# A change to a kernel

A Trainium2 kernel in raw Bass. Each change is traced through the code before it is run; then its result is given, and at the end why.

## The inputs

The reference program's inputs, by name, type and shape:

~~~text
x: float32 [100000, 96]
src: int32 [50000]
dst: int32 [50000]
edge_attr_32: float32 [50000, 32]
edge_attr_96: float32 [50000, 96]
L0_gnn_mW1: float32 [128, 96]
L0_gnn_mb1: float32 [96]
L0_gnn_mW2: float32 [96, 96]
L0_gnn_mb2: float32 [96]
L0_gnn_gW1: float32 [128, 96]
L0_gnn_gb1: float32 [96]
L0_gnn_gW2: float32 [96, 1]
L0_gnn_gb2: float32 [1]
L0_gnn_uW1: float32 [192, 96]
L0_gnn_ub1: float32 [96]
L0_gnn_uW2: float32 [96, 96]
L0_gnn_ub2: float32 [96]
L0_gnn_ln_g: float32 [96]
L0_gnn_ln_b: float32 [96]
L1_gnn_Wm1: float32 [192, 96]
L1_gnn_bm1: float32 [96]
L1_gnn_Wm2: float32 [96, 96]
L1_gnn_bm2: float32 [96]
L1_gnn_Wu1: float32 [192, 96]
L1_gnn_bu1: float32 [96]
L1_gnn_Wu2: float32 [96, 96]
L1_gnn_bu2: float32 [96]
L2_gnn_W: float32 [96, 96]
L2_gnn_b: float32 [96]
L3_gnn_W0: float32 [96, 96]
L3_gnn_b0: float32 [96]
L3_gnn_W1: float32 [96, 96]
L3_gnn_b1: float32 [96]
L3_gnn_W2: float32 [96, 96]
L3_gnn_b2: float32 [96]
~~~

## The kernel

This version passes the check below. Parts that the changes do not touch are left out, as marked.

~~~python
from contextlib import ExitStack
import concourse.bass as bass
from concourse import mybir
F32 = mybir.dt.float32
F16 = mybir.dt.float16
I32 = mybir.dt.int32
ALU = mybir.AluOpType
ACT = mybir.ActivationFunctionType
P = 128
D = 96
DA = 32
N = 100000
E = 50000
G = 4
GE = G * P
EG = 98
ET = EG * G
E_PAD = EG * GE
NG = (N + GE - 1) // GE
UNROLL = 6
GI = 2
HI, LO = 98, 1024
# ... lines 23 to 25 left out
GUESS = float(0x5F1FFFF9)
NEWTON = 2.38924456
SCALE = 0.703952253
CUBE = (-3 / 8 * SCALE ** 5, 10 / 8 * SCALE ** 3, -15 / 8 * SCALE)
ROOT = 12
# ... lines 31 to 33 left out
    def __init__(self, sem, base=0):
        self.sem, self.base = sem, base
def need(eng, count, value):
    sem, base = (count.sem, count.base) if isinstance(count, Count) else (count, 0)
    if not isinstance(value, int) or value > 0:
        eng.wait_ge(sem, value + base)
class Group:
    def __init__(self, turn, c):
        self.turn, self.c = turn, c
        self.j = c if turn is None else turn * UNROLL + c
    def shift(self, by):
        return Group(self.turn, self.c + by)
    def at(self, slots):
        return self.c % slots
# ... lines 48 to 57 left out
def pipelined(eng, n, stages):
    most = max(stage[1] for stage in stages)
    last = max([n + most] + [stage[2] for stage in stages if len(stage) > 2])
    first = (most + 2 * UNROLL - 1) // UNROLL * UNROLL
    turns = (n - 1 - first) // UNROLL
    def step(g):
        for stage, lag, *always in stages:
            if g.turn is not None or (always and g.c < always[0]) or (not always and 0 <= g.c - lag < n):
                stage(g.shift(-lag))
    for i in range(first):
        step(Group(None, i))
    with eng.Fori(0, turns) as turn:
        for c in range(UNROLL):
            step(Group(turn, first + c))
    for i in range(first + turns * UNROLL, last):
        step(Group(None, i))
def build(nc, a, out):
    with ExitStack() as ctx:
        def sb(name, shape, dt=F32):
            return ctx.enter_context(nc.sbuf_tensor(name, shape, dt))
        def sem(name):
            return ctx.enter_context(nc.semaphore(name))
        def dram(name, shape, dt=F32):
# ... lines 81 to 84 left out
        t1 = dram("t1", (E_PAD + N, D))
        t2 = dram("t2", (E_PAD + N + E_PAD, D))
# ... lines 87 to 89 left out
        before = sb("before", [HI, HI])
# ... lines 91 to 100 left out
        wm1 = sb("wm1", [D, 2, D])
# ... lines 102 to 106 left out
        bias = sb("bias", [D, 5])
        rows = sb("rows", [P, 5, D])
# ... lines 109 to 122 left out
        row_dst = sb("row_dst", [P, ET])
        row_src3 = sb("row_src3", [P, ET])
        row_srcc = sb("row_srcc", [P, ET])
# ... lines 126 to 132 stand in the diff
        home = sb("home", [HI, LO])
        has = sb("has", [HI, LO])
        off = sb("off", [HI, 1])
        info = sb("info", [HI, LO, 2])
        idx = sb("idx", [P, 6, 2, G], I32)
        idx_out = sb("idx_out", [P, 3, G], I32)
# ... lines 139 to 144 stand in the diff
        mv = sb("mv", [P, 3, 3, G, 2])
        var = sb("var", [P, 3 * G])
# ... lines 147 to 152 left out
        rstd = sb("rstd", [P, 3, 3, G])
        nmr = sb("nmr", [P, 3, 3, G])
# ... lines 155 to 161 stand in the diff
        v1 = g1
        gate = sb("gate", [P, 2, 2, G])
# ... lines 164 to 168 left out
        dst_row = sb("dst_row", [P, 3, GE + 1], I32)
        drop = sb("drop", [P, 3, G, D])
# ... lines 171 to 176 stand in the diff
        blk = xn[0:LB, 0:4, :, :].rearrange("p s c d -> p (s c d)").rearrange("p (k b e) -> p k b e", k=3, b=4)
        xo = sb("xo", [P, 3, G, D])
        oo = sb("oo", [P, 3, G, D])
        bank = [ctx.enter_context(nc.psum_tensor(f"bank{i}", [P, 512], F32)) for i in range(8)]
# ... lines 181 to 194 left out
        table_step = sem("table_step")
# ... lines 196 to 199 left out
        nd_made = sem("nd_made")
        ns_made = sem("ns_made")
        dve_turn = sem("dve_turn")
# ... lines 203 to 205 left out
        def Phase(tag, n, counts, slots, own=(), after=None):
            made = {}
            for name in counts:
                made[name] = Count(sem(f"{tag}_{name}")) if after is None else \
                    Count(after[name].sem, after[name].base + after["n"] * after["counts"][name])
            for name, (many, dmas) in slots.items():
                made[name] = []
                for s in range(many):
                    if after is None:
                        made[name].append(Count(sem(f"{tag}_{name}{s}")))
                        continue
                    extra = 16 if name == "attr" and s == (EG - 1) % many else 0
                    last = after[name][s]
                    base = last.base + ended(after["n"], many, s, after["slots"][name][1]) + extra
                    made[name].append(Count(last.sem, base))
            for name in own:
# ... lines 222 to 228 stand in the diff
                   dict(xs=(6, G), xd=(6, G), attr=(3, 1), dst=(3, 1), x_out=(3, 1)), ["root0"])
        e1 = Phase("edge", EG, dict(e0["counts"], msg=1, upd=1, xb=0), e0["slots"], ["root1"], after=e0)
        e0["root"], e1["root"] = e0["root0"], e1["root1"]
# ... lines 232 to 253 left out
        def _(sp):
# ... lines 255 to 287 left out
            for k, name in enumerate(("L0_gnn_ln_g", "L0_gnn_ln_b", "L3_gnn_b0", "L3_gnn_b1", "L3_gnn_b2")):
                load(rows[:, k, :], a[name].partition_broadcast(P))
            sp.wait_ge(weights_in, 16 * n_weights[0])
# ... lines 291 to 297 stand in the diff
                need(sp, dn["upd"], 7 * (g.j - 5))
                sp.sem_inc(sp_turn, 1)
                need(sp, dn["xb"], g.j - 5)
                sp.sem_inc(sp_turn, 1)
                sp.dma_start(xd[:, g.at(6), :, :], node_view(a["x"], node_start(g.j))).then_inc(dn["x_in"][g.at(6)].sem, 16)
            def dense_store_x1(g):
                need(sp, dn["upd"], 7 * (g.j + 1))
                if is_last_group(g, NG):
                    before = g.shift(-1)
                    need(sp, dn["x1_out"][before.at(6)], landed(before, 6))
                sp.sem_inc(sp_turn, 1)
                sp.dma_start(node_view(t1, node_start(g.j) + E_PAD), xn[:, g.at(6), :, :])\
                    .then_inc(dn["x1_out"][g.at(6)].sem, 16)
            def dense_store_x2(g):
                need(sp, dn["fin"], g.j + 1)
                sp.sem_inc(sp_turn, 1)
# ... lines 314 to 317 left out
                    need(sp, dn["o_out"][before.at(3)], landed(before, 3))
                sp.sem_inc(sp_turn, 1)
# ... lines 320 to 326 stand in the diff
                def edge_load(g):
                    s = g.at(3)
                    if ph is e0:
                        need(sp, ph["tr"], g.j - 2)
                        sp.sem_inc(sp_turn, 1)
                    else:
                        need(sp, ph["msg"], g.j - 2)
                        sp.sem_inc(sp_turn, 1)
                    need(sp, ph["same"], 2 * (g.j - 2))
                    sp.sem_inc(sp_turn, 1)
                    first = g.j * GE
                    if is_last_group(g, EG):
                        full = (E - first) // P
                        rest = E - first - full * P
                        sp.dma_start(into[:, s, 0:full, :], attr[first:first + full * P, :]
                                     .rearrange("(c p) d -> p c d", p=P)).then_inc(ph["attr"][s].sem, 16)
                        sp.dma_start(into[0:rest, s, full, :], attr[E - rest:E, :]).then_inc(ph["attr"][s].sem, 16)
                    else:
                        sp.dma_start(into[:, s, :, :], edge_view(attr, first)).then_inc(ph["attr"][s].sem, 16)
                    sp.dma_start(dst_row[:, s, :], dstp[bass.ds(first, GE + 1)].partition_broadcast(P))\
                        .then_inc(ph["dst"][s].sem, 16)
                def edge_store(g):
                    need(sp, ph["upd"], last * (g.j + 1))
                    sp.sem_inc(sp_turn, 1)
# ... lines 351 to 357 stand in the diff
                    source = e1 if k == 0 else conv[0]
                    for s in range(3):
                        need(sp, source["x_out"][s], ended(EG, 3, s))
                if k == 0:
                    need(sp, e1["upd"], EG)
                def conv_load(g):
                    need(sp, ph["same"], 2 * (g.j - 2))
                    if k in (0, 3):
                        sp.sem_inc(sp_turn, 1)
                        need(sp, ph["upd"], 2 * (g.j - 5))
                    sp.sem_inc(sp_turn, 1)
                    sp.dma_start(dst_row[:, g.at(3), :], dstp[bass.ds(g.j * GE, GE + 1)].partition_broadcast(P))\
                        .then_inc(ph["dst"][g.at(3)].sem, 16)
                    if k in (0, 3):
                        first = g.j * GE + (E_PAD + N if k == 3 else 0)
                        sp.dma_start(xd[:, g.at(6), :, :], edge_view(t2, first)).then_inc(ph["res"][g.at(6)].sem, 16)
                def conv_store(g):
                    need(sp, ph["upd"], 2 * (g.j + 1))
                    sp.sem_inc(sp_turn, 1)
# ... lines 377 to 388 left out
        def _(pool):
# ... lines 390 to 394 left out
            nc.gpsimd.affine_select(out=before[:], in_=before[:], compare_op=ALU.is_ge, fill=1.0, base=0,
                                    pattern=[[-1, HI]], channel_multiplier=1).then_inc(consts, 1)
            nc.gpsimd.iota(iota_lo_i[:], pattern=[[1, LO]], base=0, channel_multiplier=0).then_inc(consts, 1)
            nc.gpsimd.iota(iota_hi_i[:], pattern=[[1, P]], base=0, channel_multiplier=0).then_inc(consts, 1)
            nc.gpsimd.iota(home_i[:], pattern=[[1, LO]], base=E_PAD, channel_multiplier=LO).then_inc(consts, 1)
            def gather(into, table, indices, done):
# ... lines 401 to 412 stand in the diff
            def info_gather(g):
                need(pool, dn["kept"], g.j - 2)
                need(pool, dn["idx"], g.j + 1)
                pool.sem_inc(pool_turn, 1)
                for which in range(2):
                    for c in range(GI):
                        gather(got[:, g.at(3), which, c, :], info_d[:, :], idx[:, g.at(6), which, c:c + 1],
                               dn["got"][g.at(3)])
            def wide(row):
                return row.unsqueeze(1).broadcast_to([P, G, D])
            def dense_xb(g):
                need(pool, dn["x_in"][g.at(6)], landed(g, 6))
                need(pool, dn["upd"], 7 * (g.j - 2))
                pool.sem_inc(pool_turn, 1)
                nc.gpsimd.tensor_tensor(xb[:, g.at(3), :, :], xd[:, g.at(6), :, :], wide(rows[:, 1, :]), ALU.add)\
                    .then_inc(dn["xb"].sem, 1)
            def dense_oo(g):
                need(pool, dn["fin"], g.j + 1)
                need(pool, dn["o_out"][g.at(3)], freed(g, 3))
# ... lines 432 to 438 stand in the diff
                        need(pool, dn["x1_out"][s], ended(NG, 6, s))
                    for s in range(3):
                        need(pool, e0["x_out"][s], ended(EG, 3, s))
                else:
                    need(pool, dn["upd"], 7 * NG)
                    need(pool, dn["fin"], NG)
                    for s in range(6):
                        need(pool, dn["x1_out"][s], ended(NG, 6, s))
                def edge_gather(g):
                    need(pool, ph["norm"], g.j - 5)
# ... lines 449 to 453 left out
                    pool.sem_inc(pool_turn, 1)
# ... lines 455 to 458 left out
                def edge_xb(g):
                    need(pool, ph["xd"][g.at(6)], landed(g, 6, G))
                    need(pool, ph["upd"], 5 * (g.j - 5))
# ... lines 462 to 468 stand in the diff
                    if k == 0:
                        need(pool, dn["x2_out"][s], ended(NG, 3, s))
# ... lines 471 to 478 left out
                def conv_gather(g):
                    need(pool, ph["h"], g.j - 5)
                    need(pool, ph["idx"], g.j + 1)
                    pool.sem_inc(pool_turn, 1)
                    for c in range(G):
                        gather(xs[:, g.at(6), c, :], t[:, :], idx[:, g.at(6), 0, c:c + 1], ph["xs"][g.at(6)])
                def scatter(g):
                    need(pool, ph["upd"], 2 * (g.j + 1))
                    pool.sem_inc(pool_turn, 1)
# ... lines 488 to 492 left out
                def conv_root(g):
# ... lines 494 to 498 left out
                    pool.sem_inc(pool_turn, 1)
                    nc.gpsimd.tensor_tensor(rstd[:, g.at(3), 0, :], mve[:, g.at(3), :],
# ... lines 501 to 509 stand in the diff
            def normed(into, x, b, q):
                for c in range(G):
                    ins = nc.scalar.activation(into[:, c, :], x[:, c, :], ACT.Relu, bias=nmr[:, b, q, c:c + 1],
                                               scale=rstd[:, b, q, c:c + 1])
                return ins
            def norm1(g):
                need(act, dn["root"], ROOT * (g.j + 1))
# ... lines 517 to 525 stand in the diff
                nc.scalar.activation(hdT[:, g.at(2), :], bank[0][0:D, :], ACT.Copy).then_inc(dn["r1"].sem, 1)
            def gelu1(g):
                need(act, dn["z1"], g.j + 1)
                need(act, dn["u1"], g.j - 1)
                nc.scalar.activation(u1[0:D, g.at(2), :], bank[1][0:D, :], ACT.Gelu, bias=bias[:, 2:3])\
                    .then_inc(dn["g1"].sem, 1)
            def evac2(g):
                need(act, dn["t2"], g.j + 1)
                need(act, dn["z2"], g.j - 1)
                nc.scalar.activation(hsT[0:D, g.at(2), :], bank[3][0:D, :], ACT.Copy).then_inc(dn["r2"].sem, 1)
            def relu2(g):
                need(act, dn["z2"], g.j + 1)
                need(act, dn["u2"], g.j - 1)
# ... lines 539 to 545 stand in the diff
                    b = g.shift(2).at(3)
                    need(act, ph["root"], ROOT * (g.j + 2 + 1))
# ... lines 548 to 551 left out
                    normed(hd[:, g.at(6), :, :], xd[:, g.at(6), :, :], b, 1).then_inc(ph["norm"].sem, 1)
                def evac(g):
# ... lines 554 to 561 stand in the diff
                    if first:
                        nc.scalar.activation(m1[0:D, g.at(2), :], bank[2][0:D, :], ACT.Gelu, bias=bias[:, 0:1])
# ... lines 564 to 568 left out
                def message(g):
# ... lines 570 to 578 left out
                    for c in range(G):
                        ins = nc.scalar.activation(msg[:, g.at(2), c, 0:D], mg[:, c, 0:D], ACT.Copy,
                                                   scale=gate[:, g.at(2), 1, c:c + 1])
                    ins.then_inc(ph["msg"].sem, 1)
                def update_act(g):
                    need(act, ph["z"], g.j + 1)
# ... lines 585 to 591 stand in the diff
                    need(act, ph["seg"], g.j - 1)
                    if k == 0:
                        need(act, ph["nmr"], g.j + 1)
                        normed(msg[:, g.at(2), :, 0:D], xs[:, g.at(6), :, :], b, 0).then_inc(ph["h"].sem, 1)
# ... lines 596 to 600 left out
                    for c in range(G):
                        if k == 1:
                            ins = nc.scalar.activation(msg[:, g.at(2), c, 0:D], xs[:, g.at(6), c, :], ACT.Relu,
                                                       bias=scaled[:, b, 1, c:c + 1], scale=scaled[:, b, 0, c:c + 1])
                        else:
                            ins = nc.scalar.activation(msg[:, g.at(2), c, 0:D], xs[:, g.at(6), c, :], ACT.Relu,
                                                       scale=now[:, g.at(6), 0, c:c + 1])
# ... lines 608 to 612 left out
        def _(pe):
# ... lines 614 to 622 left out
            def count(g):
# ... lines 624 to 632 left out
            pe.wait_ge(table_step, 2)
            nc.tensor.matmul(bank[5][0:HI, 0:1], before[:], cum[:, LO - 1:LO], start=True, stop=True)\
                .then_inc(offs, 1)
            def products(into, w, x, done):
                nc.tensor.matmul(into, w, x, start=True, stop=True).then_inc(done.sem, 1)
            def tr1(g):
# ... lines 639 to 642 left out
                ins.then_inc(dn["t1"].sem, 1)
            def z1(g):
                need(pe, dn["r1"], g.j + 1)
                need(pe, dn["g1"], g.j)
                products(bank[1][0:D, :], uw1[:, 0, :], hdT[:, g.at(2), :], dn["z1"])
            def out1(g):
                need(pe, dn["g1"], g.j + 1)
                need(pe, dn["upd"], 7 * (g.j - 2) + 1)
                for c in range(G):
                    ins = nc.tensor.matmul(tok(bank[2 + 4 * g.at(2)])[:, c, :], u1[:, g.at(2), c * P:(c + 1) * P],
                                           uw2[:], start=True, stop=True)
                ins.then_inc(dn["u1"].sem, 1)
            def tr2(g):
# ... lines 656 to 659 left out
                ins.then_inc(dn["t2"].sem, 1)
            def z2(g):
# ... lines 662 to 664 left out
            def out2(g):
# ... lines 666 to 669 left out
                                           wu2[:], start=True, stop=True)
                ins.then_inc(dn["u2"].sem, 1)
# ... lines 672 to 678 stand in the diff
                def tr(g):
                    w = P if first else D
# ... lines 681 to 688 left out
                    ins.then_inc(ph["tr"].sem, 1)
                def hid(g):
                    need(pe, ph["trr"], g.j + 1)
                    need(pe, ph["act"], g.j)
                    if first:
                        nc.tensor.matmul(bank[2][0:D, :], mw1[:], hsT[:, g.at(2), :], start=True, stop=True)
# ... lines 695 to 701 stand in the diff
                    need(pe, ph["msg"], 3 * g.j if first else g.j)
                    mg = tok(bank[4], D + 1)
# ... lines 704 to 710 left out
                def seg(g):
# ... lines 712 to 717 left out
                    ins.then_inc(ph["seg"].sem, 1)
                def upd_z(g):
# ... lines 720 to 726 stand in the diff
                    need(pe, ph["g"], g.j + 1)
                    need(pe, ph["upd"], 5 * (g.j - 1) + 1 if first else g.j)
                    for c in range(G):
                        ins = nc.tensor.matmul(tok(bank[7])[:, c, :], u1[:, g.at(2), c * P:(c + 1) * P],
# ... lines 731 to 737 stand in the diff
            for k, ph in enumerate(conv):
                m = D + 1 if k == 0 else D
                def seg(g):
# ... lines 741 to 746 left out
                    ins.then_inc(ph["seg"].sem, 1)
# ... lines 748 to 757 left out
        def _(dve):
# ... lines 759 to 802 left out
            def one_hot(g):
                need(dve, counted, g.j - 1)
                dve.sem_inc(dve_turn, 1)
# ... lines 806 to 811 left out
            dve.wait_ge(counted, ET)
# ... lines 813 to 816 left out
            nc.vector.memset(has[:], 1.0).then_inc(table_step, 1)
            dve.wait_ge(table_step, 1)
            nc.vector.tensor_tensor_scan(cum[:], has[:], degi[:], 0.0, ALU.mult, ALU.add).then_inc(table_step, 1)
            dve.wait_ge(offs, 1)
            nc.vector.tensor_copy(off[:], bank[5][0:HI, 0:1])
            nc.vector.tensor_scalar(has[:], degi[:], 0.0, None, ALU.is_gt).then_inc(table_step, 1)
            dve.wait_ge(table_step, 3)
            nc.vector.tensor_scalar(cum[:], cum[:], off[:, 0:1], -1.0, ALU.add, ALU.add).then_inc(table_step, 1)
            dve.wait_ge(table_step, 4)
            nc.vector.tensor_tensor(cum[:], cum[:], home[:], ALU.subtract).then_inc(table_step, 1)
            dve.wait_ge(table_step, 5)
# ... lines 828 to 833 stand in the diff
                for c in range(G):
                    ins = nc.vector.bn_stats(stats[:, q, c, :], x[:, c, :])
                ins.then_inc(step.sem, 1)
                need(dve, step, at + 1)
                dve.sem_inc(dve_turn, 1)
                for c in range(G):
                    ins = nc.vector.bn_aggr(into[:, c, :], stats[:, q, c, :])
                ins.then_inc(step.sem, 1)
                need(dve, step, at + 2)
                dve.sem_inc(dve_turn, 1)
            def roots_of(ph, readers):
                def roots(g):
# ... lines 846 to 849 left out
                    v.tensor_scalar(var[:], mv[:, b, :, :, 1].rearrange("p q c -> p (q c)"), EPS, None, ALU.add)\
                        .then_inc(ph["root"].sem, 1)
                    need(dve, ph["root"], at + 1)
                    v.tensor_single_scalar(half[:], var[:].bitcast(I32), 1, ALU.arith_shift_right)\
                        .then_inc(ph["root"].sem, 1)
                    need(dve, ph["root"], at + 2)
                    v.tensor_scalar(guess[:].bitcast(I32), half[:], -1.0, GUESS, ALU.mult, ALU.add)\
                        .then_inc(ph["root"].sem, 1)
                    need(dve, ph["root"], at + 3)
                    v.tensor_tensor(sq[:, 0, :], guess[:], guess[:], ALU.mult).then_inc(ph["root"].sem, 1)
                    need(dve, ph["root"], at + 4)
                    v.tensor_tensor(res[:, 0, :], sq[:, 0, :], var[:], ALU.mult).then_inc(ph["root"].sem, 1)
                    need(dve, ph["root"], at + 5)
                    v.scalar_tensor_tensor(out=root1[:], in0=res[:, 0, :], scalar=-NEWTON, in1=guess[:],
                                           op0=ALU.add, op1=ALU.mult).then_inc(ph["root"].sem, 1)
                    need(dve, ph["root"], at + 6)
                    v.tensor_tensor(sq[:, 1, :], root1[:], root1[:], ALU.mult).then_inc(ph["root"].sem, 1)
                    need(dve, ph["root"], at + 7)
                    v.tensor_tensor(res[:, 1, :], sq[:, 1, :], var[:], ALU.mult).then_inc(ph["root"].sem, 1)
                    need(dve, ph["root"], at + 8)
                    v.tensor_scalar(sq[:, 0, :], res[:, 1, :], CUBE[0], CUBE[1], ALU.mult, ALU.add)\
                        .then_inc(ph["root"].sem, 1)
                    need(dve, ph["root"], at + 9)
                    v.tensor_tensor(sq[:, 1, :], sq[:, 0, :], res[:, 1, :], ALU.mult).then_inc(ph["root"].sem, 1)
                    need(dve, ph["root"], at + 10)
                    r = rstd[:, b, :, :].rearrange("p q c -> p (q c)")
                    v.scalar_tensor_tensor(out=r, in0=sq[:, 1, :], scalar=CUBE[2], in1=root1[:],
                                           op0=ALU.add, op1=ALU.mult).then_inc(ph["root"].sem, 1)
                    need(dve, ph["root"], at + 11)
                    v.scalar_tensor_tensor(out=nmr[:, b, :, :].rearrange("p q c -> p (q c)"),
                                           in0=mv[:, b, :, :, 0].rearrange("p q c -> p (q c)"), scalar=-1.0, in1=r,
                                           op0=ALU.mult, op1=ALU.mult).then_inc(ph["root"].sem, 1)
                return roots
            def wide(row):
                return row.unsqueeze(1).broadcast_to([P, G, D])
            def dense_moments(g):
                need(dve, dn["x_in"][g.at(6)], landed(g, 6))
                dve.sem_inc(dve_turn, 1)
                moments(xd[:, g.at(6), :, :], mv[:, g.at(3), 0, :, :], 0, dn["mom"], 2 * g.j)
            def update_y(ph, g, hd_slot, u_bank, per, b, q):
                nc.vector.tensor_tensor(y[:, g.at(2), :, :], hd[:, hd_slot, :, :], tok(u_bank), ALU.add)\
                    .then_inc(ph["upd"].sem, 1)
                need(dve, ph["upd"], per * g.j + 1)
                moments(y[:, g.at(2), :, :], mv[:, b, q, :, :], q, ph["upd"], per * g.j + 1)
            def update_x(ph, g, lag, per, q, into, shifted):
                b = g.shift(lag).at(3)
                need(dve, ph["root"], ROOT * (g.j + lag + 1))
                dve.sem_inc(dve_turn, 1)
                for c in range(G):
                    ins = nc.vector.scalar_tensor_tensor(out=yg[:, g.at(2), c, :], in0=y[:, g.at(2), c, :],
                                                         scalar=mv[:, b, q, c, 0:1], in1=rows[:, 0, :],
                                                         op0=ALU.subtract, op1=ALU.mult)
                ins.then_inc(ph["upd"].sem, 1)
                need(dve, ph["upd"], per * g.j + 4)
                for c in range(G):
                    ins = nc.vector.scalar_tensor_tensor(out=into[:, c, :], in0=yg[:, g.at(2), c, :],
                                                         scalar=rstd[:, b, q, c:c + 1], in1=shifted[:, c, :],
                                                         op0=ALU.mult, op1=ALU.add)
                ins.then_inc(ph["upd"].sem, 1)
# ... lines 909 to 923 stand in the diff
                need(dve, dn["oo"], g.j - 2)
                dve.sem_inc(dve_turn, 1)
                nc.vector.tensor_tensor(xo[:, g.at(3), :, :], xn[:, g.at(6), :, :], tok(bank[5 + 2 * g.at(2)]), ALU.add)\
                    .then_inc(dn["fin"].sem, 1)
            def info_idx(g):
                need(dve, dn["got"][g.at(3)], freed(g, 3, 2 * GI))
                dve.sem_inc(dve_turn, 1)
                nc.vector.tensor_copy(idx[:, g.at(6), 0, 0:GI], src_at[:, bass.ds(g.j * GI, GI)])
                nc.vector.tensor_copy(idx[:, g.at(6), 1, 0:GI], dst_at[:, bass.ds(g.j * GI, GI)])\
                    .then_inc(dn["idx"].sem, 1)
            def info_keep(g):
                need(dve, dn["got"][g.at(3)], landed(g, 3, 2 * GI))
                dve.sem_inc(dve_turn, 1)
                nc.vector.tensor_copy(row_src[:, bass.ds(g.j * GI, GI)], got[:, g.at(3), 0, :, 0])
                nc.vector.tensor_copy(ns[:, bass.ds(g.j * GI, GI)], got[:, g.at(3), 0, :, 1])
# ... lines 939 to 948 stand in the diff
            need(dve, dn["oo"], NG)
            need(dve, dn["kept"], NG)
# ... lines 951 to 955 left out
            nc.vector.tensor_tensor(row_src3[:], row_src[:], in_tab[:], ALU.add).then_inc(idx_step, 1)
            dve.wait_ge(idx_step, 3)
            def match_of(ph):
                def match(g):
                    s = g.at(3)
                    need(dve, ph["dst"][s], landed(g, 3))
                    need(dve, ph["seg"], g.j - 2)
                    need(dve, ph["agg"], G * (g.j - 2))
                    dve.sem_inc(dve_turn, 1)
                    here = dst_row[:, s, 1:1 + GE].rearrange("p (c e) -> p c e", e=P)
                    nc.vector.tensor_tensor(
                        same[:, s, :, :], here,
                        cols[:, 1, bass.ds(g.j * G, G)].unsqueeze(2).broadcast_to([P, G, P]),
                        ALU.is_equal).then_inc(ph["same"].sem, 1)
                    nc.vector.tensor_tensor(
                        goes_on[:, s, :, :], here,
                        dst_row[:, s, 0:GE].rearrange("p (c e) -> p c e", e=P)[:, :, 0:1].broadcast_to([P, G, P]),
                        ALU.is_equal).then_inc(ph["same"].sem, 1)
                return match
            def sums_of(ph, b, m, done):
                def sums(g):
# ... lines 977 to 990 left out
            for ph in (e0, e1):
                first = ph is e0
                def take_idx(g):
# ... lines 994 to 998 left out
                    nc.vector.tensor_copy(idx[:, s, 1, :], (dst_at if first else row_dst)[:, bass.ds(g.j * G, G)])\
                        .then_inc(ph["idx"].sem, 1)
                def edge_moments(g):
# ... lines 1002 to 1004 left out
                    dve.sem_inc(dve_turn, 1)
# ... lines 1006 to 1008 left out
                    ins.then_inc(ph["mom"].sem, 1)
                    need(dve, ph["mom"], 2 * g.j + 1)
                    dve.sem_inc(dve_turn, 1)
# ... lines 1012 to 1014 left out
                    ins.then_inc(ph["mom"].sem, 1)
                    need(dve, ph["mom"], 2 * g.j + 2)
                def times_drop(g):
# ... lines 1018 to 1020 left out
                    nc.vector.tensor_tensor(msg[:, g.at(2), :, 0:D], tok(bank[4], D + 1)[:, :, 0:D],
                                            drop[:, g.at(3), :, :], ALU.mult).then_inc(ph["msg"].sem, 1)
# ... lines 1023 to 1034 stand in the diff
                        .then_inc(ph["upd"].sem, 1)
                def read_rows(g):
                    return ((ph["norm"], g.j - 4 if g.turn is not None else min(g.j - 4, EG)),)
                if not first:
                    for s in range(3):
                        need(dve, e0["x_out"][s], ended(EG, 3, s))
# ... lines 1041 to 1049 stand in the diff
                pipelined(dve, EG, stages)
                need(dve, ph["z"], EG)
                need(dve, ph["norm"], EG)
            for k, ph in enumerate(conv):
# ... lines 1054 to 1058 left out
                nc.vector.memset(aggT[:, 2, GE - 1:GE], 0.0).then_inc(idx_step, 1)
                dve.wait_ge(idx_step, 5 + k)
                def take_idx(g):
# ... lines 1062 to 1065 left out
                    dve.sem_inc(dve_turn, 1)
# ... lines 1067 to 1069 left out
                    nc.vector.tensor_copy(idx[:, s, 0, :], where[:, bass.ds(g.j * G, G)]).then_inc(ph["idx"].sem, 1)
# ... lines 1071 to 1085 left out
                        .then_inc(ph["nmr"].sem, 1)
# ... lines 1087 to 1105 left out
                        nc.vector.tensor_copy(deg[:, bass.ds(g.j * G, G)], u[:, :, D]).then_inc(ph["upd"].sem, 1)
# ... lines 1107 to 1111 left out
                        ins.then_inc(ph["upd"].sem, 1)
# ... lines 1113 to 1119 left out
                        ins.then_inc(ph["upd"].sem, 2)
                        return
                    ins.then_inc(ph["upd"].sem, 1)
# ... lines 1123 to 1126 left out
                        .then_inc(ph["upd"].sem, 1)
                sums = sums_of(ph, lambda g: bank[g.at(2)], m, ph["u"])
                if k >= 2:
                    stages = [(match_of(ph), 2), (sums, 3), (finish, 4)]
                else:
                    stages = [(minus_mean, 3)] + ([(times_ns, 3)] if k == 1 else []) + \
                        [(row_moments, 2), (match_of(ph), 2), (sums, 4), (finish, 5)]
# ... lines 1134 to 1140 stand in the diff
        'L1_gnn_Wm1', 'L1_gnn_bm1', 'L1_gnn_Wm2', 'L1_gnn_bm2', 'L1_gnn_Wu1', 'L1_gnn_bu1', 'L1_gnn_Wu2',
        'L1_gnn_bu2', 'L2_gnn_W', 'L2_gnn_b', 'L3_gnn_W0', 'L3_gnn_b0', 'L3_gnn_W1', 'L3_gnn_b1',
# ... lines 1143 to 1159 left out
~~~

## The check

Each version is built for the chip and then run in the instruction-level simulator with its race detector on. The run must end, and the outputs must be finite and agree with the reference within bounds. A version can fail by a data race, a semaphore race, a deadlock, NaN or inf, wrong values, a read of memory that it has not written, or a refusal by the build. The simulator fills memory that was never written with NaN and refuses most reads of bytes that still belong to an earlier tile.

## Change 1, to the kernel above

~~~diff
--- before.py
+++ after.py
@@ -126,7 +126,6 @@
         ns = sb("ns", [P, ET])
         nd = sb("nd", [P, ET])
         hot_hi = sb("hot_hi", [P, 2, 2, P], F16)
-        hot_lo = sb("hot_lo", [P, 2, 2, LO], F16)
         degi = sb("degi", [HI, LO])
         deg = sb("deg", [P, ET])
         cum = sb("cum", [HI, LO])
@@ -139,6 +138,8 @@
         got = sb("got", [P, 3, 2, GI, 2])
         xs = sb("xs", [P, 6, G, D])
         xd = sb("xd", [P, 6, G, D])
+        hot_lo = xd[:].rearrange("p s c d -> p (s c d)")[:, 0:2 * LO].bitcast(F16)\
+            .rearrange("p (s w n) -> p s w n", s=2, w=2)
         hs = sb("hs", [P, 3, G, P])
         hd = sb("hd", [P, 6, G, D])
         stats = sb("stats", [P, 3, G, 6])
@@ -155,7 +156,7 @@
         scaled = sb("scaled", [P, 3, 2, G])
         neg_half = sb("neg_half", [P, 1])
         hsT = sb("hsT", [P, 2, GE])
-        hdT = sb("hdT", [D, 3, GE])
+        hdT = sb("hdT", [D, 6, GE])
         m1 = sb("m1", [D + 1, 2, GE])
         g1 = sb("g1", [D + 1, 2, GE])
         u1 = sb("u1", [D + 1, 2, GE])
@@ -171,6 +172,7 @@
         aggT = sb("aggT", [D + 1, 3, GE])
         y = sb("y", [P, 2, G, D])
         yg = sb("yg", [P, 2, G, D])
+        yx = sb("yx", [P, G, D])
         xb = sb("xb", [P, 3, G, D])
         dego = xb[0:HI, :, :, :].rearrange("p s c d -> p (s c d)")[:, 0:LO]
         xn = sb("xn", [P, 6, G, D])
@@ -222,7 +224,7 @@
                 made[name] = Count(sem(f"{tag}_{name}"))
             return dict(made, n=n, counts=counts, slots=slots)
         dn = Phase("dense", NG, dict(norm=1, mom=2, t1=1, r1=1, z1=1, g1=1, u1=1, upd=7, t2=1, r2=1, z2=1, g2=1,
-                                     u2=1, fin=1, norm2=1, xb=1, oo=1, idx=1, kept=1),
+                                     u2=1, fin=1, norm2=1, norm_y=1, xb=1, oo=1, idx=1, kept=1),
                    dict(x_in=(6, 1), x1_out=(6, 1), x2_out=(3, 1), o_out=(3, 1), got=(3, 2 * GI)), ["root"])
         e0 = Phase("edge", EG, dict(idx=1, mom=2, norm=1, same=2, tr=1, trr=1, hid=1, act=1, tok=1, msg=3, seg=1,
                                     agg=G, z=1, g=1, u=1, upd=5, xb=1),
@@ -291,7 +293,7 @@
             for c, k in ((c1, 2), (c2, 3)):
                 sp.dma_start(c[E_PAD:E_PAD + 1, :], rows[0:1, k, :]).then_inc(rows_ready, 16)
             sp.wait_ge(table_step, 7)
-            sp.wait_ge(ns_made, 1)
+            sp.wait_ge(ns_made, 10)
             sp.dma_start(info_d.rearrange("(h l) c -> h (l c)", l=LO), info[:].rearrange("h l c -> h (l c)"))\
                 .then_inc(info_out, 16)
             def dense_load(g):
@@ -320,7 +322,7 @@
                 sp.dma_start(node_view(t2, node_start(g.j) + E_PAD), xo[:, g.at(3), :, :])\
                     .then_inc(dn["x2_out"][g.at(3)].sem, 16)
                 sp.dma_start(node_view(out, node_start(g.j)), oo[:, g.at(3), :, :]).then_inc(dn["o_out"][g.at(3)].sem, 16)
-            pipelined(sp, NG, [(dense_load, 0), (dense_store_x1, 5), (dense_store_x2, 8)])
+            pipelined(sp, NG, [(dense_load, 0), (dense_store_x1, 6), (dense_store_x2, 9)])
             def edge_phase(ph, t, last, behind):
                 attr = a["edge_attr_32"] if ph is e0 else a["edge_attr_96"]
                 into = hs[:, :, :, D:D + DA] if ph is e0 else drop[:, :, :, :]
@@ -351,7 +353,7 @@
                     sp.dma_start(edge_view(t, g.j * GE), xo[:, g.at(3), :, :]).then_inc(ph["x_out"][g.at(3)].sem, 16)
                 pipelined(sp, EG, [(edge_load, 1), (edge_store, behind)])
             need(sp, dn["t2"], NG)
-            edge_phase(e0, t1, 5, 8)
+            edge_phase(e0, t1, 5, 9)
             edge_phase(e1, t2, 1, 7)
             for k, ph in enumerate(conv):
                 if k in (0, 3):
@@ -401,12 +403,7 @@
                 nc.gpsimd.indirect_dma_start(
                     out=into, out_offset=None, in_=table,
                     in_offset=bass.IndirectOffsetOnAxis(ap=indices, axis=0)).then_inc(done.sem, 16)
-            def root(into, of, done):
-                nc.gpsimd.tensor_tensor(into, of, neg_half[0:of.shape[0], 0:1].broadcast_to(list(of.shape)), ALU.pow)\
-                    .then_inc(done, 1)
-            pool.wait_ge(table_step, 1)
             pool.wait_ge(const_step, 1)
-            root(info[:, :, 1], dego, ns_made)
             pool.wait_ge(info_out, 16)
             pool.wait_ge(weights_in, 16 * n_weights[0])
             pool.wait_ge(idx_step, 1)
@@ -432,7 +429,7 @@
                 pool.sem_inc(pool_turn, 1)
                 nc.gpsimd.tensor_tensor(oo[:, g.at(3), :, :], xo[:, g.at(3), :, :], wide(relu_b2[:]), ALU.add)\
                     .then_inc(dn["oo"].sem, 1)
-            pipelined(pool, NG, [(dense_xb, 1), (info_gather, 0), (dense_oo, 6)])
+            pipelined(pool, NG, [(dense_xb, 1), (info_gather, 0), (dense_oo, 7)])
             for ph, t in ((e0, a["x"]), (e1, t1)):
                 if ph is e1:
                     for s in range(6):
@@ -462,7 +459,7 @@
                     pool.sem_inc(pool_turn, 1)
                     nc.gpsimd.tensor_tensor(xn[:, g.at(6), :, :], xd[:, g.at(6), :, :], wide(rows[:, 1, :]), ALU.add)\
                         .then_inc(ph["xb"].sem, 1)
-                pipelined(pool, EG, [(edge_gather, 0)] + ([(edge_xb, 2)] if ph is e0 else []))
+                pipelined(pool, EG, [(edge_gather, 0)] + ([(edge_xb, 3)] if ph is e0 else []))
             for k, ph in enumerate(conv):
                 before_ph = e1 if k == 0 else conv[k - 1]
                 for s in range(3):
@@ -501,9 +498,6 @@
                                             neg_half[:, 0:1].broadcast_to([P, G]), ALU.pow).then_inc(ph["std"].sem, 1)
                 pipelined(pool, EG, [(conv_gather, 0)] + ([(conv_root, 2)] if k < 2 else []) +
                           ([(scatter, 5)] if k == 3 else []))
-                if k == 0:
-                    need(pool, ph["upd"], 2 * EG)
-                    root(nd[:], deg[:], nd_made)
         @block.scalar
         def _(act):
             act.wait_ge(weights_in, 16 * n_weights[0])
@@ -517,9 +511,17 @@
                 need(act, dn["upd"], 7 * (g.j - 3) + 1)
                 normed(hd[:, g.at(3), :, :], xd[:, g.at(6), :, :], g.at(3), 0).then_inc(dn["norm"].sem, 1)
             def norm2(g):
-                need(act, dn["root"], ROOT * (g.j + 3 + 1))
+                need(act, dn["root"], ROOT * (g.j + 4 + 1))
                 need(act, dn["t2"], g.j - 2)
-                normed(hs[:, g.at(3), :, 0:D], xn[:, g.at(6), :, :], g.shift(3).at(3), 2).then_inc(dn["norm2"].sem, 1)
+                normed(hs[:, g.at(3), :, 0:D], xn[:, g.at(6), :, :], g.shift(4).at(3), 2).then_inc(dn["norm2"].sem, 1)
+            def norm_y(g):
+                b = g.shift(2).at(3)
+                need(act, dn["root"], ROOT * (g.j + 2 + 1))
+                need(act, dn["upd"], 7 * (g.j - 2) + 4)
+                for c in range(G):
+                    ins = nc.scalar.activation(yg[:, g.at(2), c, :], y[:, g.at(2), c, :], ACT.Identity,
+                                               bias=nmr[:, b, 1, c:c + 1], scale=rstd[:, b, 1, c:c + 1])
+                ins.then_inc(dn["norm_y"].sem, 1)
             def evac1(g):
                 need(act, dn["t1"], g.j + 1)
                 need(act, dn["z1"], g.j - 1)
@@ -539,7 +541,7 @@
                 nc.scalar.activation(v1[0:D, g.at(2), :], bank[4][0:D, :], ACT.Relu, bias=bias[:, 4:5])\
                     .then_inc(dn["g2"].sem, 1)
             act.wait_ge(const_step, 1)
-            pipelined(act, NG, [(gelu1, 1), (relu2, 4), (norm1, 0), (norm2, 3), (evac1, 0), (evac2, 3)])
+            pipelined(act, NG, [(gelu1, 1), (relu2, 5), (norm1, 0), (norm2, 4), (evac1, 0), (norm_y, 2), (evac2, 4)])
             for ph in (e0, e1):
                 first = ph is e0
                 def norms(g):
@@ -554,8 +556,8 @@
                     need(act, ph["tr"], g.j + 1)
                     need(act, ph["hid"], g.j - 1)
                     nc.scalar.activation(hsT[0:P if first else D, g.at(2), :], bank[0][0:P if first else D, :], ACT.Copy)
-                    need(act, ph["z"], g.j - 2)
-                    nc.scalar.activation(hdT[:, g.at(3), :], bank[1][0:D, :], ACT.Copy).then_inc(ph["trr"].sem, 1)
+                    need(act, ph["z"], g.j - 5)
+                    nc.scalar.activation(hdT[:, g.at(6), :], bank[1][0:D, :], ACT.Copy).then_inc(ph["trr"].sem, 1)
                 def hidden(g):
                     need(act, ph["hid"], g.j + 1)
                     need(act, ph["tok"], g.j - 1)
@@ -585,7 +587,10 @@
                     need(act, ph["u"], g.j - 1)
                     nc.scalar.activation(u1[0:D, g.at(2), :], bank[6][0:D, :], ACT.Gelu if first else ACT.Relu,
                                          bias=bias[:, 2:3] if first else bias[:, 4:5]).then_inc(ph["g"].sem, 1)
-                pipelined(act, EG, [(norms, 2)] + ([(message, 3)] if first else []) + [(evac, 2), (update_act, 5), (hidden, 2)])
+                if first:
+                    pipelined(act, EG, [(norms, 2), (message, 4), (update_act, 6), (hidden, 3), (evac, 2)])
+                else:
+                    pipelined(act, EG, [(norms, 2), (evac, 2), (update_act, 5), (hidden, 2)])
             for k, ph in enumerate(conv):
                 def rows_in(g):
                     b = g.at(3)
@@ -672,7 +677,7 @@
             pe.wait_ge(col_step, 3)
             pe.wait_ge(table_step, 7)
             pe.wait_ge(const_step, 1)
-            pipelined(pe, NG, [(z1, 1), (z2, 4), (out1, 1), (out2, 4), (tr1, 0), (tr2, 3)])
+            pipelined(pe, NG, [(z1, 1), (z2, 5), (out1, 1), (out2, 5), (tr1, 0), (tr2, 4)])
             need(pe, dn["fin"], NG)
             for ph in (e0, e1):
                 first = ph is e0
@@ -695,7 +700,7 @@
                         products(bank[3][0:D, :], gw1[:], hsT[:, g.at(2), :], ph["hid"])
                     else:
                         nc.tensor.matmul(bank[2][0:D, :], wm1[:, 0, :], hsT[0:D, g.at(2), :], start=True, stop=False)
-                        nc.tensor.matmul(bank[2][0:D, :], wm1[:, 1, :], hdT[:, g.at(3), :], start=False, stop=True)\
+                        nc.tensor.matmul(bank[2][0:D, :], wm1[:, 1, :], hdT[:, g.at(6), :], start=False, stop=True)\
                             .then_inc(ph["hid"].sem, 1)
                 def tokens(g):
                     need(pe, ph["act"], g.j + 1)
@@ -720,7 +725,7 @@
                     w = uw1 if first else wu1
                     need(pe, ph["agg"], G * (g.j + 1))
                     need(pe, ph["g"], g.j)
-                    nc.tensor.matmul(bank[6][0:D, :], w[:, 0, :], hdT[:, g.at(3), :], start=True, stop=False)
+                    nc.tensor.matmul(bank[6][0:D, :], w[:, 0, :], hdT[:, g.at(6), :], start=True, stop=False)
                     nc.tensor.matmul(bank[6][0:D, :], w[:, 1, :], aggT[0:D, g.at(3), :], start=False, stop=True)\
                         .then_inc(ph["z"].sem, 1)
                 def upd_u(g):
@@ -731,7 +736,7 @@
                                                (uw2 if first else wu2)[:], start=True, stop=True)
                     ins.then_inc(ph["u"].sem, 1)
                 if first:
-                    pipelined(pe, EG, [(seg, 4), (tokens, 3), (tr, 2), (upd_u, 6), (upd_z, 5), (hid, 2)])
+                    pipelined(pe, EG, [(seg, 5), (tokens, 4), (upd_u, 7), (upd_z, 6), (hid, 3), (tr, 2)])
                 else:
                     pipelined(pe, EG, [(seg, 4), (tokens, 3), (tr, 2), (upd_z, 5), (hid, 2), (upd_u, 5)])
                 need(pe, ph["upd"], (5 if first else 1) * EG)
@@ -828,6 +833,25 @@
             nc.vector.tensor_tensor(cum[:], cum[:], has[:], ALU.mult).then_inc(table_step, 1)
             dve.wait_ge(table_step, 6)
             nc.vector.tensor_tensor(info[:, :, 0], cum[:], home[:], ALU.add).then_inc(table_step, 1)
+            def degree_roots(into, of, scratch, done):
+                p, q, r, t = scratch
+                v = nc.vector
+                def then(ins, step):
+                    ins.then_inc(done, 1)
+                    dve.wait_ge(done, step)
+                then(v.tensor_single_scalar(p.bitcast(I32), of.bitcast(I32), 1, ALU.arith_shift_right), 1)
+                then(v.tensor_scalar(q.bitcast(I32), p.bitcast(I32), -1.0, GUESS, ALU.mult, ALU.add), 2)
+                then(v.tensor_tensor(p, q, q, ALU.mult), 3)
+                then(v.tensor_tensor(r, p, of, ALU.mult), 4)
+                then(v.scalar_tensor_tensor(out=t, in0=r, scalar=-NEWTON, in1=q, op0=ALU.add, op1=ALU.mult), 5)
+                then(v.tensor_tensor(p, t, t, ALU.mult), 6)
+                then(v.tensor_tensor(r, p, of, ALU.mult), 7)
+                then(v.tensor_scalar(p, r, CUBE[0], CUBE[1], ALU.mult, ALU.add), 8)
+                then(v.tensor_tensor(q, p, r, ALU.mult), 9)
+                then(v.scalar_tensor_tensor(out=into, in0=q, scalar=CUBE[2], in1=t, op0=ALU.add, op1=ALU.mult), 10)
+            x_flat = [b[:, :, :, :].rearrange("p s c d -> p (s c d)") for b in (xs, xd, hd)]
+            degree_roots(info[:, :, 1], dego,
+                         [b[0:HI, i * LO:(i + 1) * LO] for b in x_flat[0:2] for i in range(2)], ns_made)
             dve.wait_ge(weights_in, 16 * n_weights[0])
             nc.vector.tensor_scalar(relu_b2[:], rows[:, 4, :], 0.0, None, ALU.max).then_inc(idx_step, 1)
             def moments(x, into, q, step, at):
@@ -909,15 +933,23 @@
             def dense_y(g):
                 need(dve, dn["u1"], g.j + 1)
                 dve.sem_inc(dve_turn, 1)
+                need(dve, dn["norm_y"], g.j - 1)
+                dve.sem_inc(dve_turn, 1)
                 update_y(dn, g, g.at(3), bank[2 + 4 * g.at(2)], 7, g.shift(2).at(3), 1)
             def dense_x(g):
                 need(dve, dn["xb"], g.j + 1)
                 need(dve, dn["x1_out"][g.at(6)], freed(g, 6))
                 need(dve, dn["fin"], g.j - 5)
                 dve.sem_inc(dve_turn, 1)
-                update_x(dn, g, 2, 7, 1, xn[:, g.at(6), :, :], xb[:, g.at(3), :, :])
+                need(dve, dn["norm_y"], g.j + 1)
+                dve.sem_inc(dve_turn, 1)
+                nc.vector.tensor_tensor(yx[:], yg[:, g.at(2), :, :], wide(rows[:, 0, :]), ALU.mult)\
+                    .then_inc(dn["upd"].sem, 1)
+                need(dve, dn["upd"], 7 * g.j + 4)
+                nc.vector.tensor_tensor(xn[:, g.at(6), :, :], yx[:], xb[:, g.at(3), :, :], ALU.add)\
+                    .then_inc(dn["upd"].sem, 1)
                 need(dve, dn["upd"], 7 * g.j + 5)
-                moments(xn[:, g.at(6), :, :], mv[:, g.shift(3).at(3), 2, :, :], 2, dn["upd"], 7 * g.j + 5)
+                moments(xn[:, g.at(6), :, :], mv[:, g.shift(4).at(3), 2, :, :], 2, dn["upd"], 7 * g.j + 5)
             def dense_finish(g):
                 need(dve, dn["u2"], g.j + 1)
                 need(dve, dn["x2_out"][g.at(3)], freed(g, 3))
@@ -939,10 +971,11 @@
                 nc.vector.tensor_copy(row_dst[:, bass.ds(g.j * GI, GI)], got[:, g.at(3), 1, :, 0])\
                     .then_inc(dn["kept"].sem, 1)
             def read_dense(g):
-                return ((dn["norm"], g.j - 2), (dn["norm2"], g.j - 5))
+                done = ((dn["norm"], g.j - 2), (dn["norm_y"], g.j - 4), (dn["norm2"], g.j - 6))
+                return done if g.turn is not None else [(count, min(value, NG)) for count, value in done]
             dve.wait_ge(info_out, 16)
-            pipelined(dve, NG, [(info_idx, 0), (dense_moments, 0), (dense_y, 2), (roots_of(dn, read_dense), 0, NG + 3),
-                                (dense_x, 2), (info_keep, 2), (dense_finish, 5)])
+            pipelined(dve, NG, [(info_idx, 0), (dense_moments, 0), (dense_y, 2), (roots_of(dn, read_dense), 0, NG + 4),
+                                (dense_x, 3), (info_keep, 2), (dense_finish, 6)])
             need(dve, dn["fin"], NG)
             for s in range(3):
                 need(dve, dn["x2_out"][s], ended(NG, 3, s))
@@ -1023,12 +1056,12 @@
                 def new_y(g):
                     need(dve, ph["u"], g.j + 1)
                     dve.sem_inc(dve_turn, 1)
-                    update_y(ph, g, g.at(6), bank[7], 5, g.shift(7).at(3), 2)
+                    update_y(ph, g, g.at(6), bank[7], 5, g.shift(8).at(3), 2)
                 def new_x(g):
                     need(dve, ph["x_out"][g.at(3)], freed(g, 3))
                     if first:
                         need(dve, ph["xb"], g.j + 1)
-                        update_x(ph, g, 7, 5, 2, xo[:, g.at(3), :, :], xn[:, g.at(6), :, :])
+                        update_x(ph, g, 8, 5, 2, xo[:, g.at(3), :, :], xn[:, g.at(6), :, :])
                         return
                     need(dve, ph["u"], g.j + 1)
                     nc.vector.tensor_tensor(xo[:, g.at(3), :, :], xd[:, g.at(6), :, :], tok(bank[7]), ALU.add)\
@@ -1041,9 +1074,9 @@
                     nc.vector.memset(aggT[:, 2, GE - 1:GE], 0.0).then_inc(idx_step, 1)
                     dve.wait_ge(idx_step, 4)
                 sums = sums_of(ph, lambda g: bank[5], D, ph["z"])
-                roots = (roots_of(ph, read_rows), 0, EG + (7 if first else 2))
+                roots = (roots_of(ph, read_rows), 0, EG + (8 if first else 2))
                 if first:
-                    stages = [(take_idx, 0), (edge_moments, 2), (match_of(ph), 2), (new_y, 7), roots, (sums, 4), (new_x, 7)]
+                    stages = [(take_idx, 0), (edge_moments, 2), (match_of(ph), 3), (new_y, 8), roots, (sums, 5), (new_x, 8)]
                 else:
                     stages = [(take_idx, 0), (edge_moments, 2), roots, (match_of(ph), 2), (new_x, 6),
                               (times_drop, 3), (sums, 4)]
@@ -1134,7 +1167,7 @@
                 pipelined(dve, EG, [(take_idx, 0)] + stages)
                 if k == 0:
                     need(dve, ph["upd"], 2 * EG)
-                    dve.wait_ge(nd_made, 1)
+                    degree_roots(nd[:], deg[:], [x_flat[2][:, i * ET:(i + 1) * ET] for i in range(4)], nd_made)
 _INS = ['x', 'src', 'dst', 'edge_attr_32', 'edge_attr_96',
         'L0_gnn_mW1', 'L0_gnn_mb1', 'L0_gnn_mW2', 'L0_gnn_mb2', 'L0_gnn_gW1', 'L0_gnn_gb1', 'L0_gnn_gW2',
         'L0_gnn_gb2', 'L0_gnn_uW1', 'L0_gnn_ub1', 'L0_gnn_uW2', 'L0_gnn_ub2', 'L0_gnn_ln_g', 'L0_gnn_ln_b',
~~~

### Trace

**Step 1, the hunks in order.**
- `hot_lo` becomes an F16 view of `xd`.
- `hdT` grows from 3 to 6 slots. `yx` [P, G, D] is new.
- `norm_y=1` is a new count of the dense phase.
- SP waits `ns_made` 10. Dense stores move to lags 6 and 9, the e0 store to 9.
- Pool loses `root` and both calls of it, with the wait `table_step` 1. `dense_oo` moves to 7, `edge_xb` to 3.
- Act: `norm2` shifts by 4; new `norm_y` writes `yg`; dense and e0 lags move; `evac` uses `hdT` modulo 6 and waits `z` at `g.j - 5`.
- PE: dense `z2`, `out2`, `tr2` each one later; e0 stages one later; `hdT` modulo 6.
- DVE: `degree_roots` replaces both pool roots. `dense_y` waits `norm_y`; `dense_x` uses `yx`, its lag going from 2 to 3; q=2 moments go to `g.shift(4)`; roots end at NG + 4. The e0 lags move by one.

**Step 2, space.** `hot_lo` held 2·2·1024·2 = 8192 bytes per partition. Added are 3·512·4 = 6144 for `hdT` and 4·96·4 = 1536 for `yx`, together 7680. The sum falls by 512 bytes.

**Step 3, `hot_lo` over `xd`.** `xd` has 6·4·96 = 2304 floats and the view takes 2048, which is 4096 F16 elements = 2·2·1024. Does another writer reach these bytes while `count` still reads them? The DVE scratch in `xd` is written after `dve.wait_ge(counted, ET)`. The SP loads into `xd` come after `sp.wait_ge(ns_made, 10)`, and that is the last step of `degree_roots`. Both are closed by those waits.

**Step 4, `degree_roots`.** The sequence is shift, guess, square, times `of`, Newton, square, times `of`, two cubic terms, last product: ten increments. Each is followed by `dve.wait_ge(done, step)` with steps 1 to 10, so each same-engine read follows a completed write; the Trainium skill's VectorE page states that such a read is not made safe by the drain. Scratch p, q, r, t are 1024-float halves of `xs` and `xd`, on partitions 0 to 97. For `nd`, four pieces of 392 floats fit `hd`'s 2304. Both int32 views are bitcast in the shift and in the guess, and the algebra matches `roots`. A zero degree would overflow, but the former `pow` with -0.5 would have given inf there too; the line that fills `dego` is left out.

**Step 5, the removed pool waits.** The wait on `table_step` 1 protected the read of `dego`. That read is now on DVE, after its own `dve.wait_ge(table_step, 1)`. `nd_made` is waited inside the call.

**Step 6, moments slots of the dense phase.** At DVE step c the order is `info_idx`(c), `dense_moments`(c), `dense_y`(c-2), `roots`(c), `dense_x`(c-3). `dense_y` writes slot (c-2+2)%3 = c%3 before `roots` reads it. `dense_x` writes q=2 at (c-3+4)%3 = (c+1)%3, read by the next `roots`. `norm2` at lag 4 waits ROOT·(j+5), the matching call. The slots agree.

**Step 7, `norm_y`.** For j it waits root 12·(j+3), given by `roots`(j+2), in the same step as `dense_y`(j). `dense_x`(j) comes one step later and waits `norm_y` j+1. Does `norm_y` free `yg` properly? It waits `upd` 7·(j-2)+4, meant as the `yx` product of group j-2. That meaning depends on how `upd` is counted, the next question.

**Step 8, the order of `upd` increments.** Each group gives 7: in `update_y` one for y and two from `moments`; in `dense_x` one for `yx`, one for `xn`, two from `moments`. The constants presume that all 7 of group j precede any of group j+1. With the former lags 2 and 2, `dense_y`(j) and `dense_x`(j) were in one step, so that held. With lags 2 and 3 it must be run by hand.
- Step 2: `dense_y`(0). `need(dve, ph["upd"], per * g.j + 1)` is 1, value 1. `moments` at 1: waits 2 and 3 are met by its own increments. `upd` = 3. `dense_x` would have j = -1, so `0 <= g.c - lag < n` skips it.
- Step 3: `dense_y`(1) comes before `dense_x`(0) in the list. It waits `u1` ≥ 2; `norm_y` ≥ 0 is no wait. The add into `y` makes `upd` = 4. Then the wait is 7·1 + 1 = 8.

Who could bring `upd` from 4 to 8? Every printed increment of `dn["upd"]` is made by DVE in `update_y`, `moments` or `dense_x`. The next ones are the two of `moments`(1), after this wait, then the four of `dense_x`(0), later still on the same queue. The queue is in order and stands at the wait. The value remains 4.

**Step 9, does step 3 get reached?** `dense_y`(1) needs PE `out1`(1). Its wait `upd` 7·(1-2)+1 is negative, so absent. `norm1`(1) needs `roots`(1), which ran at step 1; `tr1`, `evac1`, `z1` and `gelu1` follow from it, with only older frees, though the bodies of `tr1` and `norm1`'s first lines are partly left out. `roots`(2) at step 2 comes after `dense_y`(0); its read waits `norm` 0, `norm_y` -2 and `norm2` -4 are absent. Should `u1` not arrive, the phase stalls as well. No Fori relief: first is a multiple of 6, so step 3 is in the unrolled head, with exact integer values.

**Step 10, the other engines.** SP `dense_store_x1`(0) waits 7, PE `out1`(3) waits 8. All starve behind value 4. No semaphore outside the group can release DVE.

**Step 11, the e0 phase, briefly.** `new_y` and `new_x` both have lag 8, so five increments per group stay contiguous there. `hdT` modulo 6: `evac`(g) waits `z` g-5, so group g-6 has been read. `tr` at 2 and `upd_z` at 6 fit in six slots.

**Step 12, weighing.** The preamble's new accesses are closed by their waits, and the space total shrinks. The interleaving of `upd` is met on every schedule at the fourth dense step: DVE waits for 8 when only 4 can exist. The forecast is a hang early in the dense phase.

Verdict before the run: it deadlocks (chance of passing: 3 in 100).

### Result

The version deadlocked.

~~~text
DeadlockException: Deadlock detected!
simulate(): machine quiescent with 9 timeline(s) still parked — deadlock:
  Core 0: DVE waits for an instruction of its own.
  The program has branches, so an instruction said to be still to come may never run.
  Core 0: DVE is stuck at I-13485 (BNStats, kernel.py:859): dense_upd (Sem129) is 4 and must be >= 8. DVE I-13488 (BNStats, kernel.py:859) would add 1, but comes 3 instructions after this wait, on the same engine; 149 more instructions would add to it.
  Core 0: PE is stuck at I-8924 (EventSemaphore, just before kernel.py:647): dense_norm (Sem122) is 3 and must be >= 4. ACT I-6251 (Activation, kernel.py:506) would add 1, but comes 4 instructions after I-6247, where ACT is stuck; 18 more instructions would add to it.
  Core 0: PL is stuck at I-2678 (EventSemaphore, just before kernel.py:424): dense_upd (Sem129) is 4 and must be >= 7. DVE I-13488 (BNStats, kernel.py:859) would add 1, but comes 3 instructions after I-13485, where DVE is stuck; 149 more instructions would add to it.
  Core 0: SP is stuck at I-122 (EventSemaphore, just before kernel.py:304): dense_upd (Sem129) is 4 and must be >= 7. DVE I-13488 (BNStats, kernel.py:859) would add 1, but comes 3 instructions after I-13485, where DVE is stuck; 149 more instructions would add to it.
  Core 0: ACT is stuck at I-6247 (EventSemaphore, jus
~~~

## Trying a fix

Step 8 found it: DVE stands at `dense_upd` 4, needing 8, behind `dense_y`(1); PL and SP need 7 of the same count. While the two stages share `upd` and its constants stay, the repair must put `dense_x`(j) before `dense_y`(j+1). Listing `dense_x` first does so and keeps lag 3 and every constant.

~~~diff
--- before.py
+++ after.py
@@ -975,6 +975,6 @@
                 return done if g.turn is not None else [(count, min(value, NG)) for count, value in done]
             dve.wait_ge(info_out, 16)
-            pipelined(dve, NG, [(info_idx, 0), (dense_moments, 0), (dense_y, 2), (roots_of(dn, read_dense), 0, NG + 4),
-                                (dense_x, 3), (info_keep, 2), (dense_finish, 6)])
+            pipelined(dve, NG, [(info_idx, 0), (dense_moments, 0), (dense_x, 3), (dense_y, 2),
+                                (roots_of(dn, read_dense), 0, NG + 4), (info_keep, 2), (dense_finish, 6)])
             need(dve, dn["fin"], NG)
             for s in range(3):
~~~

At step c `dense_x`(c-3) now precedes `dense_y`(c-2), so each group's seven increments are contiguous. Its `norm_y` needs only `roots`(c-1). The q=2 moments now precede `roots`(c), but write slot (c+1)%3, last read by `roots`(c-2) and next by `roots`(c+1). No space or count changes. The risk is a second fault in left-out lines or in the later phases, which this run never reached. Chance of passing: 85 in 100.

The patched version passed the check.

The run confirms that the reorder ends the deadlock and that the outputs pass; the patched version was not run on a chip. It cures the fault and keeps both lags. The forecast's "Its `norm_y` needs only `roots`(c-1)" is false: `norm_y`(c-3) also waits `upd` 7·(c-5)+4. Given up: `dense_y` now queues behind the waits of `dense_x`. Lag 2 for `dense_x`, after the roots, is another place, untested.

## Why change 1 failed

`update_y` and `moments` take their waits from `per * g.j`, with `per` 7, so one count serves both stages only while all increments of a group precede any of the next. Before the change `dense_y` and `dense_x` shared lag 2, and one step gave the whole group.

A chip would hang too (not run): the Trainium skill's PSUM page calls the VectorE queue strict FIFO, and its hang page lists unsatisfiable waits.

The trace in hindsight. The verdict was right, and step 8 decided it.

Step 10 is false in "PE out1(3) waits 8 ... All starve behind value 4". The 8 is that wait's value, but PE stops earlier, at dense_norm 3 needing 4. ACT is parked four instructions before the fourth activation of `norm1(3)`, likely on `root`, since `roots(3)` follows the stuck `dense_y(1)`.

Step 9 is false in "norm1's first lines are partly left out": both its waits and its body are printed. `tr1` really is partly left out, and step 9 rested on it; the message settles that step 3 was reached. Step 10 also names the wrong SP wait: `kernel.py:304` is the `dma_start` of `dense_load`, so SP is held at `dense_load(6)`, which asks for 7·(6-5) = 7 and comes before `dense_store_x1(0)` in the same step; the two values only happen to be equal. Step 1 is too broad in "e0 stages one later" and "The e0 lags move by one": PE `tr` stays at 2, and DVE `take_idx` and `edge_moments` stay at 0 and 2. Step 4 is loose in "1024-float halves of `xs` and `xd`": each buffer has 2304 floats per partition, and the scratch is two pieces of 1024 from each.

The slot analysis of step 6 also serves the patched version: `dense_x`(c-3) writes slot (c+1)%3, which `roots`(c) does not read, so it may precede that call.

To carry over. When a software pipeline gives two stages that share one semaphore different lags, list the increments in the new program order and recompute every absolute wait, above all waits on the engine that makes the increments. The order of the stages within a step decides that order as much as the lags do.
